# A change to a kernel

A Trainium2 kernel in raw Bass. Each change is traced through the code before it is run; then its result is given, and at the end why.

## The inputs

From the reference program:

~~~python
kernel_name = 'mk_gnn_preln_d2_gnn_r64_57b8d2'
~~~

The reference program's inputs, by name, type and shape:

~~~text
x: float32 [100000, 64]
src: int32 [25000]
dst: int32 [25000]
edge_attr_32: float32 [25000, 32]
L0_gnn_W_conv: float32 [64, 64]
L0_gnn_b_conv: float32 [64]
L0_gnn_W_res: float32 [64, 64]
L0_gnn_b_res: float32 [64]
L0_gnn_gamma: float32 [64]
L0_gnn_beta: float32 [64]
L1_gnn_W_m1: float32 [160, 80]
L1_gnn_b_m1: float32 [80]
L1_gnn_W_m2: float32 [80, 64]
L1_gnn_b_m2: float32 [64]
L1_gnn_W_c1: float32 [128, 96]
L1_gnn_b_c1: float32 [96]
L1_gnn_W_c2: float32 [96, 64]
L1_gnn_b_c2: float32 [64]
~~~

## The kernel

This version passes the check below. Parts that the changes do not touch are left out, as marked.

~~~python
from contextlib import ExitStack
import concourse.bass as bass
from concourse import mybir
F32 = mybir.dt.float32
BF16 = mybir.dt.bfloat16
I32 = mybir.dt.int32
ALU = mybir.AluOpType
ACT = mybir.ActivationFunctionType
AX = mybir.AxisListType.X
P = 128
D = 64
DE = 32
# ... lines 13 to 17 left out
R = 16
RD = R * D
K = RD // P
STEP = P * R
HALF = 512
# ... lines 23 to 27 left out
NEWTON = 10
XS = 6
CS = 3
RS = 4
MS = 8
class Stage:
    def __init__(self, sem, incs=1):
        self.sem, self.incs = sem, incs
    def after(self, step, k=None):
        return step * self.incs + (self.incs if k is None else k)
    def part(self, eng, step, k):
        if step >= 0:
            eng.wait_ge(self.sem, step * self.incs + k)
    def done(self, eng, step):
        self.part(eng, step, self.incs)
class Slots:
    def __init__(self, sems, incs=16):
        self.sems, self.incs = sems, incs
    def of(self, step):
        return self.sems[step % len(self.sems)]
    def after(self, step):
        return (step // len(self.sems) + 1) * self.incs
    def done(self, eng, step):
        if step >= 0:
            eng.wait_ge(self.of(step), self.after(step))
    def all_done(self, eng, steps):
# ... lines 54 to 60 stand in the diff
    PT = (N - NS * STEP) // R
    NG = E // EG
    assert PT * R + NS * STEP == N and PT <= P and NG == NS and PT * EJ + NG * EG == E
    assert N < 1 << 20 and NS % 2 == 0
    S = NS + 1
    G = NG + 1
    PAIRS = NS // 2 + 1
    H1, H2 = 80, 96
    with ExitStack() as ctx:
        def sb(name, shape, dt=F32):
            return ctx.enter_context(nc.sbuf_tensor(name, shape, dt))
        def pb(name):
            return ctx.enter_context(nc.psum_tensor(name, [P, 2 * HALF], F32))
        def sem(name):
            return ctx.enter_context(nc.semaphore(name))
# ... lines 76 to 80 left out
        r_rows = nc.dram_tensor("r_rows", (S, P, RD), F32).ap()
        edge_x = nc.dram_tensor("edge_x", (G, P, EC), F32).ap()
        edge_r = nc.dram_tensor("edge_r", (G, P, EC), F32).ap()
        edge_agg = nc.dram_tensor("edge_agg", (G, P, EW), F32).ap()
        prev_row = nc.dram_tensor("prev_row", (E,), F32).ap()
# ... lines 86 to 91 stand in the diff
        shift = sb("shift", [P, 1])
        bias16 = sb("bias16", [D + 1, 2, K, D], BF16)
        packed = sb("packed", [P, t["weights"].shape[1]])
        at = {}
        c0 = 0
        for name, n in PACKED:
            at[name] = packed[:, c0:c0 + n]
            c0 += n
# ... lines 100 to 103 left out
        bres2, bm1, bm2, bc1, bc2 = at["bres2"], at["bm1"][0:H1, :], at["bm2"], at["bc1"][0:H2, :], at["bc2"]
# ... lines 105 to 113 left out
        xt = [sb(f"xt{q}", [P, RD]) for q in range(XS)]
        xc = [sb(f"xc{q}", [P, RD]) for q in range(CS)]
        sq = [sb(f"sq{q}", [P, RD]) for q in range(2)]
        hT = sb("hT", [P, RD])
        rT = [sb(f"rT{q}", [P, RD]) for q in range(2)]
        rb = [sb(f"rb{q}", [P, RD]) for q in range(2)]
        cT = [sb(f"cT{b}", [H2, 2, HALF]) for b in range(2)]
        gout = [sb(f"gout{q}", [P, RD]) for q in range(2)]
        r_junk, zero = rb[0], rb[1]
        rsum = sb("rsum", [P, 2 * S])
        rsq = sb("rsq", [P, S])
        stat = sb("stat", [P, 5, 2 * R + 2 * ER])
# ... lines 126 to 147 left out
        mask = [same[0], same[1]] + [t_[:, q * EG:(q + 1) * EG] for t_ in (rb[0], rb[1], xc[0]) for q in range(2)]
# ... lines 149 to 154 left out
        ecT = [rT[0][:, q * EG:(q + 1) * EG] for q in range(2)]
        outT = [rT[1][:, q * EG:(q + 1) * EG] for q in range(2)]
        pairT = [sq[q // 2][:, (q % 2) * EG:(q % 2 + 1) * EG] for q in range(4)]
# ... lines 158 to 163 left out
        W = [pb(f"banks{i}") for i in range(4)]
        def bank(i):
            return W[i // 2][:, (i % 2) * HALF:(i % 2 + 1) * HALF]
        bank_sum = bank(3)
        s_w = sem("weights_loaded")
        s_idx = sem("edge_idx_loaded")
        s_idx2 = sem("edge_neighbours_loaded")
        s_flat = sem("dst_windows_loaded")
# ... lines 172 to 177 stand in the diff
        s_zero = sem("agg_rows_zeroed")
        s_bnd = sem("bn_vector")
        s_bnp = sem("bn_summed")
        s_fill = sem("fill_constants")
        A_x = slots("x_loaded", XS)
        A_ctr = stage("centered", 2)
        A_sq = stage("squared")
        A_ss = stage("squares_summed")
        A_inv = stage("deviations_inverted", NEWTON + 1)
        A_h = stage("h_ready")
        A_t = stage("h_transposed", 2)
        A_ht = stage("hT_copied", 2)
        A_r = stage("r_product", 2)
        A_relu = stage("r_ready", 2)
# ... lines 192 to 220 left out
        B_x = slots("rows_loaded", XS)
# ... lines 222 to 224 left out
        B_f = stage("x2_centered", 3)
        B_sq = stage("x2_squared")
        B_ss = stage("x2_squares_summed")
# ... lines 228 to 237 left out
        B_st = slots("final_rows_stored", XS)
# ... lines 239 to 265 left out
        main = NS * STEP
        def dense_rows(a, s):
            if s < NS:
                return a[s * STEP:(s + 1) * STEP, :].rearrange("(p r) d -> p (r d)", r=R)
            return a[main:N, :].rearrange("(p r) d -> p (r d)", r=R)
        def nodes_of(s):
            return P if s < NS else PT
# ... lines 273 to 278 left out
        def is_step(s):
            return 0 <= s < S
        def is_group(g):
            return 0 <= g < G
        def blocks(a, p):
            return a if p == P else a.rearrange("f (k n) -> f k n", n=P)[:, :, 0:p]
        def rows(a):
            return a.rearrange("p (r d) -> p r d", d=D)
# ... lines 287 to 294 left out
        def idx_of(a, g, j, p):
            return a[0:p, g * EJ + j:g * EJ + j + 1]
        block = ctx.enter_context(nc.Block())
        @block.sync
        def _(sp):
# ... lines 300 to 306 stand in the diff
            sp.dma_start(packed[:, :], t["weights"]).then_inc(s_w, 16)
            load_x(2)
            load_x(3)
            sp.dma_start(zero[:, 0:2 * G * EJ].bitcast(I32).rearrange("p (k n) -> p k n", k=2),
                         t["edge_idx"][:, 2:4, :]).then_inc(s_idx2, 16)
# ... lines 312 to 315 left out
            def store_r(s):
                sp.wait_ge(A_relu.sem, A_relu.after(s))
                p = nodes_of(s)
                o, i = r_rows[s], rT[s % 2][:, :]
                if p != P:
                    o, i = blocks(o, p), blocks(i, p)
                sp.dma_start(o, i).then_inc(A_st.of(s), 16)
# ... lines 323 to 327 left out
            def stash_x(n0, n1):
                for n in range(n0, n1):
                    g = group_of(n)
                    p = edges_of(g)
                    sp.wait_ge(G_x.of(n), G_x.after(n))
                    sp.dma_start(edge_x[g][0:p, :], x_ring[n % RS][0:p, :]).then_inc(X_st.of(n), 16)
            stashed = 0
            for i in range(PAIRS):
                a = 2 * i
                for s in (a + XS, a + XS + 1):
                    if is_step(s):
                        load_x(s)
                for s in (a - 2, a - 1):
                    if is_step(s):
# ... lines 342 to 347 left out
            def load_edge_x(n):
                E_ctr.done(sp, n - 4)
                sp.wait_ge(X_st.of(n), X_st.after(n))
                g = group_of(n)
                p = edges_of(g)
                sp.dma_start(xe[n % 4][0:p, :], edge_x[g][0:p, :]).then_inc(E_x.of(n), 16)
            def load_same(to, a, g, k, p0, p1, loaded):
                c = edges_of(g) * EJ
                sp.dma_start(to[p0:p1, 0:c], a[g * EG:g * EG + c].unsqueeze(0).broadcast_to([p1 - p0, c]))\
                  .then_inc(loaded.of(k), 16)
# ... lines 358 to 360 left out
            def store_edge_r(n):
# ... lines 362 to 364 left out
                sp.dma_start(edge_r[g][0:p, :], rr[n % 6][0:p, :]).then_inc(E_st.of(n), 16)
            def zero_rows(s):
                p = nodes_of(s)
                sp.dma_start(dense_rows(agg_rows, s), zero[0:p, :]).then_inc(s_zero, 16)
# ... lines 369 to 371 left out
            store_r(S - 1)
            for i in range(PAIRS + 1):
                a = 2 * i
                due = min(G, max(PAIRS + 4 * (i + 1) // 3, a + 6))
                stash_x(stashed, due)
                stashed = due
                for n in (a, a + 1):
# ... lines 379 to 382 left out
                    for z in (2 * n, 2 * n + 1):
                        if is_step(z):
# ... lines 385 to 387 left out
            def load_rows(s):
                if s < XS:
                    sp.wait_ge(A_ctr.sem, A_ctr.after(S - 1))
                B_st.done(sp, s - XS)
                p = nodes_of(s)
                sp.dma_start(xt[s % XS][0:p, :], dense_rows(x, s)).then_inc(B_x.of(s), 16)
            def load_r(s):
                if s < 2:
                    sp.wait_ge(A_rsq.sem, A_rsq.after(S - 1))
# ... lines 397 to 399 left out
                sp.dma_start(blocks(rT[s % 2][:, :], p), blocks(r_rows[s], p)).then_inc(B_r.of(s), 16)
            def store_final(s):
                sp.wait_ge(B_fin.sem, B_fin.after(s))
                p = nodes_of(s)
                sp.dma_start(dense_rows(out, s), xt[s % XS][0:p, :]).then_inc(B_st.of(s), 16)
            def load_edges(g):
                C_as.done(sp, g - 4)
                sp.wait_ge(Y_st.of(g), Y_st.after(g))
# ... lines 408 to 411 left out
                sp.dma_start(xe[g % 4][0:p, :], edge_x[g][0:p, :]).then_inc(C_ld.of(g), 16)
                sp.dma_start(rr[g % 4][0:p, :], edge_r[g][0:p, :]).then_inc(C_ld.of(g), 16)
                sp.dma_start(ga[g % 4][0:p, :], edge_agg[g][0:p, :]).then_inc(C_ld.of(g), 16)
            def load_attr(g):
# ... lines 416 to 418 left out
                sp.dma_start(attr[q:q + DE, 0:c], eaT[:, g * EG:g * EG + c]).then_inc(C_ea.of(g), 16)
            def load_prev(g):
# ... lines 421 to 423 left out
                elif g < MS:
                    sp.wait_ge(B_rt.sem, B_rt.after(S - 1))
                    sp.wait_ge(B_t.sem, B_t.after(S - 1))
                    sp.wait_ge(B_y.sem, B_y.after(S - 1))
                load_same(mask[g % MS], prev_row, g, g, 0, P, C_sm)
            def stash_agg(g0, g1):
                for g in range(g0, g1):
                    p = edges_of(g)
                    sp.wait_ge(G_a.of(g), G_a.after(g))
                    sp.dma_start(edge_agg[g][0:p, :], agg_ring[g % RS][0:p, :]).then_inc(Y_st.of(g), 16)
# ... lines 434 to 438 left out
            for s in range(4, XS):
                load_rows(s)
            for i in range(PAIRS + 1):
                a = 2 * i
                for s in (a + 2, a + 3):
                    if is_step(s):
                        load_r(s)
                if i == PAIRS - 1:
# ... lines 447 to 451 left out
                for s in (a - 2, a - 1):
                    if is_step(s):
                        store_final(s)
                    if i > 0 and is_step(s + XS):
                        load_rows(s + XS)
# ... lines 457 to 459 left out
            for i in range(PAIRS + 1):
# ... lines 461 to 471 left out
            B_st.all_done(sp, S)
            C_put.all_done(sp, G)
        @block.gpsimd
        def _(pool):
            A = nc.gpsimd
            A.memset(ident[:, :], 0.0).then_inc(s_c, 1)
            A.memset(ones[:, :], 1.0)
            A.memset(twos[:, :], 2.0)
            A.memset(ones16[:, :], 1.0)
            pool.wait_ge(s_c, 1)
            A.affine_select(out=ident[:, :], in_=ident[:, :], compare_op=ALU.not_equal, fill=1.0,
                            base=0, pattern=[[-1, P]], channel_multiplier=1).then_inc(s_c, 1)
            limit = pool.to_reg(N - 1)
            nodes = pool.to_reg(N)
            def waits_end():
                pool.reg_add(limit, nodes, -1)
            def gather(to, table, idx, signal):
                A.indirect_dma_start(to, None, table[:, :], bass.IndirectOffsetOnAxis(ap=idx, axis=0),
                                     bounds_check=limit, oob_is_err=False).then_inc(signal, 16)
            def scatter(table, idx, rows_of, signal):
                A.indirect_dma_start(table[:, :], bass.IndirectOffsetOnAxis(ap=idx, axis=0), rows_of, None,
                                     bounds_check=limit, oob_is_err=False).then_inc(signal, 16)
            def gather_x(n):
# ... lines 495 to 498 left out
                for j in range(EJ):
                    for k, idx in enumerate((dst_idx, src_idx)):
                        c = (2 * j + k) * D
                        gather(x_ring[n % RS][0:p, c:c + D], x, idx_of(idx, g, j, p), G_x.of(n))
            def put_agg(n):
# ... lines 504 to 508 left out
                for j in range(EJ):
                    scatter(agg_rows, idx_of(put_first, g, j, p), agg_of(g, p)[:, j * D:(j + 1) * D], G_p.of(n))
            def gather_agg(g):
# ... lines 512 to 514 left out
                for j in range(EJ):
                    gather(agg_ring[g % RS][0:p, j * D:(j + 1) * D], agg_rows, idx_of(src_idx, g, j, p), G_a.of(g))
            def put_final(g):
# ... lines 518 to 521 left out
                for j in range(EJ):
                    scatter(out, idx_of(put_last, g, j, p), agg_of(g, p)[:, j * D:(j + 1) * D], C_put.of(g))
# ... lines 524 to 528 left out
            pool.wait_ge(s_zero, 16 * S)
# ... lines 530 to 534 left out
            B_st.all_done(pool, S)
# ... lines 536 to 538 left out
        def _(dve):
            V = nc.vector
            def inverse_sqrt(total, tmp, n_mean, eps, done):
                v, y, a = tmp
                done(V.tensor_scalar(v, total, n_mean, eps, ALU.mult, ALU.add))
                done(V.tensor_scalar(y.bitcast(I32), v.bitcast(I32), -0.5, MAGIC, ALU.mult, ALU.add))
                for _ in range(3):
                    done(V.scalar_tensor_tensor(out=a, in0=y, scalar=-0.5, in1=y, op0=ALU.mult, op1=ALU.mult))
                    done(V.tensor_tensor(a, a, v, ALU.mult))
                    done(V.scalar_tensor_tensor(out=y, in0=a, scalar=1.5, in1=y, op0=ALU.add, op1=ALU.mult))
            def in_stage(st, step):
                k = [0]
                def done(ins):
                    k[0] += 1
                    ins.then_inc(st.sem, 1)
                    st.part(dve, step, k[0])
# ... lines 555 to 560 stand in the diff
                V.tensor_copy(bias_part[:, 0, :, :], bias_in[:, :, :]).then_inc(s_b, 1)
                dve.wait_ge(s_b, 1)
                for i in range(2):
                    V.tensor_tensor(bias_rest[:, i, :, :], bias_in[:, :, :] if i == 0 else bias_rest[:, 0, :, :],
                                    bias_part[:, i, :, :], ALU.subtract).then_inc(s_b, 1)
                    dve.wait_ge(s_b, 2 + 2 * i)
                    V.tensor_copy(bias_part[:, i + 1, :, :], bias_rest[:, i, :, :]).then_inc(s_b, 1)
                    dve.wait_ge(s_b, 3 + 2 * i)
                for i in range(3):
                    for b in range(2):
                        V.tensor_copy(bias16[32 * i:32 * i + 1, b, :, :],
                                      cols(bias_part[32 * i:32 * i + 1, i, b, :], K)).then_inc(s_b, 1)
                dve.wait_ge(s_c, 2)
                V.tensor_tensor(fold[:, :], ident[:, 0:D], ident[:, D:P], ALU.add).then_inc(s_b, 1)
            def setup_same():
# ... lines 576 to 584 left out
                V.tensor_scalar(first[:, :], same_prev, -1.0, 1.0, ALU.mult, ALU.add).then_inc(s_v, 1)
                V.scalar_tensor_tensor(out=put_first[:, :], in0=same_prev, scalar=float(BEYOND), in1=dst_idx,
                                       op0=ALU.mult, op1=ALU.add).then_inc(s_put, 1)
                V.scalar_tensor_tensor(out=put_last[:, :], in0=same_next, scalar=float(BEYOND), in1=dst_idx,
                                       op0=ALU.mult, op1=ALU.add).then_inc(s_put, 1)
# ... lines 590 to 592 left out
            def sum_squares(total, squares, squared, step, st):
                squared.done(dve, step)
                V.tensor_reduce(total, rows(squares), AX, ALU.add).then_inc(st.sem, 1)
            def invert(pair, p, c0, c1, st, sums_st, last_step):
                sums_st.done(dve, last_step)
                inverse_sqrt(stat[0:p, 1, c0:c1], tuple(stat[0:p, i, c0:c1] for i in (2, 3, 4)), 1.0 / D, LN_EPS,
                             in_stage(st, pair))
            def subtract_mean(tile, source, total, st, step, k):
                V.tensor_reduce(total, rows(source), AX, ALU.add).then_inc(st.sem, 1)
                st.part(dve, step, k)
                V.scalar_tensor_tensor(out=rows(tile), in0=per_row(total), scalar=-1.0 / D, in1=rows(source),
                                       op0=ALU.mult, op1=ALU.add).then_inc(st.sem, 1)
            def relu_scale(tile, source, deviation, st):
                V.scalar_tensor_tensor(out=tile, in0=source, scalar=0.0, in1=per_row(deviation), op0=ALU.max,
                                       op1=ALU.mult).then_inc(st.sem, 1)
            def dstat(i, s, p):
                return stat[0:p, i, (s % 2) * R:(s % 2 + 1) * R]
# ... lines 610 to 637 stand in the diff
                E_t.done(dve, n - 4)
                E_w.done(dve, n - 4)
                subtract_mean(ec[n % 4][0:p, :], xe[n % 4][0:p, :], estat(0, n, p), E_ctr, n, 1)
            def edge_score(n):
                p = edges_of(group_of(n))
                t_ = ec[n % 4][0:p, :]
                relu_scale(rows(t_), rows(t_), estat(3, n, p), E_h)
                dve.wait_ge(E_h.sem, E_h.after(n))
                E_sc.done(dve, n - 1)
                V.tensor_tensor(rows(prod[0:p, :]), side(t_, 0), side(t_, 1), ALU.mult).then_inc(E_sc.sem, 1)
                dve.wait_ge(E_sc.sem, E_sc.after(n, 1))
                E_exp.done(dve, n - 2)
                V.tensor_reduce(score[n % 2][0:p, :], rows(prod[0:p, :]), AX, ALU.add).then_inc(E_sc.sem, 1)
# ... lines 651 to 656 left out
            def edge_scan(n):
                c = edges_of(group_of(n)) * EJ
                dve.wait_ge(E_wt.sem, E_wt.after(n))
                dve.wait_ge(E_sm.of(n), E_sm.after(n))
# ... lines 661 to 663 left out
                V.tensor_tensor_scan(sums[n % 2][:, 0:c][:, ::-1], same[n % 2][0:D + 1, 0:c][:, ::-1],
                                     bank(4 + n % 2)[0:D + 1, 0:c][:, ::-1], carry,
                                     ALU.mult, ALU.add).then_inc(E_scan.sem, 1)
            def edge_finish(n):
# ... lines 668 to 672 left out
                here = rows(agg_of(g, p))
# ... lines 674 to 678 left out
            def edge_agg_r(n):
# ... lines 680 to 684 left out
                V.tensor_tensor(rows(ragg[n % 2][0:p, :]), rows(agg_of(g, p)), side(rr[n % 6][0:p, :], 0), ALU.mult)\
                 .then_inc(E_ra.sem, 1)
            for i in range(PAIRS + 2):
# ... lines 688 to 693 left out
                for n in (a, b):
                    if is_group(n - 4):
                        edge_finish(n - 4)
                    if is_group(n):
                        p = edges_of(group_of(n))
                        sum_squares(estat(1, n, p), esq[n % 2][0:p, :], E_sq, n, E_ss)
                pair = [n for n in (a, b) if is_group(n)]
                if pair:
                    invert(i, P, 2 * R, 2 * R + ER * len(pair), E_inv, E_ss, pair[-1])
# ... lines 703 to 710 left out
            def link(ins):
                c[0] += 1
                ins.then_inc(s_bnd, 1)
                dve.wait_ge(s_bnd, c[0])
            dve.wait_ge(A_relu.sem, A_relu.after(S - 1))
            dve.wait_ge(A_rsq.sem, A_rsq.after(S - 1))
# ... lines 717 to 738 left out
            def setup_fill():
# ... lines 740 to 742 left out
                dve.wait_ge(s_c, 2)
                dve.wait_ge(s_fill, 1)
                V.tensor_tensor(fill_b[0:D, 0:D], ident[0:D, 0:D], bn[0:D, 0, :], ALU.mult).then_inc(s_fill, 1)
                for k in range(2):
                    V.tensor_copy(fill_b[D:D + 1, k * D:(k + 1) * D], bn[D:D + 1, 1, :]).then_inc(s_fill, 1)
            def x2_center(s):
                p = nodes_of(s)
                here = xt[s % XS][0:p, :]
                dve.wait_ge(B_x.of(s), B_x.after(s))
                dve.wait_ge(B_rt.sem, B_rt.after(s))
                V.tensor_tensor(here, W[0][0:p, :], here, ALU.add).then_inc(B_f.sem, 1)
                dve.wait_ge(B_f.sem, B_f.after(s, 1))
# ... lines 755 to 758 left out
            def final_rows(s):
# ... lines 760 to 763 left out
                V.tensor_tensor(here, here, gout[s % 2][0:p, :], ALU.add).then_inc(B_fin.sem, 1)
            def add_h2(s):
# ... lines 766 to 768 left out
                V.tensor_tensor(here, here, xc[s % CS][0:p, :], ALU.add).then_inc(B_y.sem, 1)
            for i in range(PAIRS + 1):
                a, b = 2 * i, 2 * i + 1
                pair = [s for s in (a, b) if is_step(s)]
# ... lines 773 to 783 left out
                for s in pair:
                    p = nodes_of(s)
                    t_ = rows(xc[s % CS][0:p, :])
# ... lines 787 to 795 left out
            def scale_r(g):
                p = edges_of(g)
                here = rows(rr[g % 4][0:p, :])
                dve.wait_ge(C_ld.of(g), C_ld.after(g))
                V.tensor_tensor(here, here, cols(bn[0:p, 0, :], ER), ALU.mult).then_inc(C_ra.sem, 1)
                here = rows(ga[g % 4][0:p, :])
                V.tensor_tensor(here, here, cols(bn[0:p, 0, :], EJ), ALU.mult).then_inc(C_ra.sem, 1)
            def fill_scan(g):
                c_ = edges_of(g) * EJ
                dve.wait_ge(C_ft.sem, C_ft.after(g))
                dve.wait_ge(C_sm.of(g), C_sm.after(g))
# ... lines 807 to 809 left out
                V.tensor_tensor_scan(fillT[g % 2][0:D, 0:c_], mask[g % MS][0:D, 0:c_], bank(0)[0:D, 0:c_], carry,
                                     ALU.mult, ALU.add).then_inc(C_fs.sem, 1)
            def edge_x2(g):
# ... lines 813 to 816 left out
                subtract_mean(ec[g % 4][0:p, :], bank(1 + g % 2)[0:p, :], estat(0, g, p), C_f, g, 1)
            def edge_h2(g):
                p = edges_of(g)
                t_ = ec[g % 4][0:p, :]
                relu_scale(rows(t_), rows(t_), estat(3, g, p), C_h)
                dve.wait_ge(C_h.sem, C_h.after(g, 1))
                dve.wait_ge(C_xd.sem, C_xd.after(g))
                here = rows(agg_of(g, p))
                V.tensor_tensor(here, here, side(t_, 0), ALU.add).then_inc(C_h.sem, 1)
            def message_scan(g):
                c_ = edges_of(g) * EJ
                dve.wait_ge(C_g2.sem, C_g2.after(g))
                dve.wait_ge(C_sm.of(g), C_sm.after(g))
# ... lines 830 to 832 left out
                V.tensor_tensor_scan(pairT[g % 4][D:P, 0:c_], mask[g % MS][D:P, 0:c_], m2T[g % 2][D:P, 0:c_], carry,
                                     ALU.mult, ALU.add).then_inc(C_ms.sem, 1)
            def edge_final(g):
                p = edges_of(g)
                here = rows(agg_of(g, p))
                dve.wait_ge(C_bt.sem, C_bt.after(g // 2))
                dve.wait_ge(C_h.sem, C_h.after(g))
                V.tensor_tensor(here, side(bank(7)[0:p, :], g % 2), here, ALU.add).then_inc(C_fin.sem, 1)
# ... lines 841 to 844 left out
            for i in range(PAIRS + 3):
                a, b = 2 * i, 2 * i + 1
                pair = [g for g in (a, b) if is_group(g)]
                if is_group(a - 4):
                    message_scan(a - 4)
                if a in pair:
# ... lines 851 to 855 left out
                if b in pair:
# ... lines 857 to 862 left out
                for g in pair:
                    p = edges_of(g)
                    sum_squares(estat(1, g, p), esq[g % 2][0:p, :], C_sq, g, C_ss)
                if pair:
                    invert(i, P, 2 * R, 2 * R + ER * len(pair), C_inv, C_ss, pair[-1])
                for g in pair:
                    edge_h2(g)
                if is_group(b + 2):
                    scale_r(b + 2)
                    fill_scan(b + 2)
        @block.scalar
# ... lines 874 to 924 stand in the diff
                A.activation(esq[n % 2][0:p, :], ec[n % 4][0:p, :], ACT.Square).then_inc(st.sem, 1)
            def edge_exp(n):
                p = edges_of(group_of(n))
                act.wait_ge(E_sc.sem, E_sc.after(n))
                E_wt.done(act, n - 2)
                A.activation(weighted[n % 2][0:p, :, D], score[n % 2][0:p, :], ACT.Exp, bias=shift[0:p, :])\
                 .then_inc(E_exp.sem, 1)
            def copy_heT(n):
# ... lines 933 to 935 left out
                A.activation(blocks(heT[n % 2][:, :], p), blocks(bank(6), p), ACT.Copy).then_inc(E_tc.sem, 1)
            def relu_edges(n):
# ... lines 938 to 941 left out
                A.activation(rr[n % 6][0:p, :], bank(7)[0:p, :], ACT.Relu).then_inc(E_relu.sem, 1)
            def square_agg(n):
# ... lines 944 to 947 left out
                A.activation(aggsq[n % 2][0:p, :], agg_of(g, p), ACT.Square).then_inc(E_asq.sem, 1)
            for i in range(PAIRS + 2):
# ... lines 950 to 961 left out
            def norm_r(s):
                p = nodes_of(s)
                act.wait_ge(B_r.of(s), B_r.after(s))
                B_rt.done(act, s - 2)
                if s < 2:
                    act.wait_ge(A_rsq.sem, A_rsq.after(S - 1))
                    act.wait_ge(s_zero, 16 * S)
                A.activation(blocks(rb[s % 2][:, :], p), blocks(rT[s % 2][:, :], p), ACT.Identity,
                             bias=bn2[:, 1:2], scale=bn2[:, 0:1]).then_inc(B_rb.sem, 1)
            def gelu_c(s, b):
                p = nodes_of(s)
                act.wait_ge(B_c.sem, B_c.after(s, b + 1))
                B_o.part(act, s - 1, b + 1)
                A.activation(blocks(cT[b][:, 0, :], p), blocks(bank(4)[0:H2, :], p), ACT.Gelu, bias=bc1[:, :])
                A.activation(blocks(cT[b][:, 1, :], p), blocks(bank(5)[0:H2, :], p), ACT.Gelu, bias=bc1[:, :])\
                 .then_inc(B_cg.sem, 1)
            def gelu_out(s, b):
                p = nodes_of(s)
                c = slice(b * HALF, (b + 1) * HALF)
                act.wait_ge(B_o.sem, B_o.after(s, b + 1))
                B_fin.done(act, s - 2)
                A.activation(gout[s % 2][0:p, c], bank(6 + b)[0:p, :], ACT.Gelu).then_inc(B_og.sem, 1)
            def copy_h2T(s, b):
                p = nodes_of(s)
                c = slice(b * HALF, (b + 1) * HALF)
                act.wait_ge(B_t.sem, B_t.after(s, b + 1))
                B_c.part(act, s - 1, b + 1)
                A.activation(blocks(hT[:, c], p), blocks(W[1][:, c], p), ACT.Copy).then_inc(B_ht.sem, 1)
# ... lines 990 to 992 left out
            for i in range(PAIRS + 1):
                a, b = 2 * i, 2 * i + 1
                p, q = a - 2, a - 1
                if is_step(p):
                    copy_h2T(p, 0)
                    copy_h2T(p, 1)
                    gelu_c(p, 0)
                    gelu_c(p, 1)
                    gelu_out(p, 0)
# ... lines 1002 to 1015 stand in the diff
                if is_step(a + 2):
                    norm_r(a + 2)
                if is_step(q):
                    gelu_out(q, 1)
                if is_step(b + 2):
                    norm_r(b + 2)
            def copy_edge(g):
# ... lines 1023 to 1026 left out
                if g == 0:
                    act.wait_ge(B_ss.sem, B_ss.after(S - 1))
                A.activation(pairT[g % 4][:, 0:c], bank(3)[:, 0:c], ACT.Copy).then_inc(C_tc.sem, 1)
            def copy_dst_x2(g):
                p = edges_of(g)
                act.wait_ge(C_f.sem, C_f.after(g))
                A.activation(rows(agg_of(g, p)), side(bank(1 + g % 2)[0:p, :], 0), ACT.Copy).then_inc(C_xd.sem, 1)
            def edge_gelu1(g):
# ... lines 1035 to 1037 left out
                A.activation(m1T[g % 2][0:H1, 0:c], bank(5)[0:H1, 0:c], ACT.Gelu, bias=bm1[:, :]).then_inc(C_g1.sem, 1)
            def edge_gelu2(g):
# ... lines 1040 to 1042 left out
                A.activation(m2T[g % 2][D:P, 0:c], bank(0)[D:P, 0:c], ACT.Gelu, bias=bm2[D:P, :])\
                 .then_inc(C_g2.sem, 1)
            def edge_gelu_c(g):
# ... lines 1046 to 1048 left out
                if g == 0:
                    act.wait_ge(B_rb.sem, B_rb.after(S - 1))
                A.activation(ecT[g % 2][0:H2, 0:c], bank(4)[0:H2, 0:c], ACT.Gelu, bias=bc1[:, :])\
                 .then_inc(C_cg.sem, 1)
            def pair_gelu_out(k):
# ... lines 1054 to 1056 left out
                A.activation(outT[k % 2][0:w, 0:c], bank(6)[0:w, 0:c], ACT.Gelu, bias=bc2[0:w, :])\
                 .then_inc(C_og.sem, 1)
            for i in range(PAIRS + 3):
# ... lines 1060 to 1080 left out
                    copy_dst_x2(b)
                if is_group(u):
                    pair_gelu_out(u // 2)
                if is_group(q):
                    edge_gelu2(q)
# ... lines 1086 to 1093 stand in the diff
                p = nodes_of(s)
                for i in range(4):
# ... lines 1096 to 1101 stand in the diff
                pe.wait_ge(A_ht.sem, A_ht.after(s, b + 1))
# ... lines 1103 to 1115 stand in the diff
                pe.wait_ge(E_w.sem, E_w.after(n))
                E_scan.done(pe, n - 2)
                for j in range(EJ):
                    ins = T.transpose(bank(4 + n % 2)[0:D + 1, j:p * EJ:EJ], weighted[n % 2][0:p, j, :],
                                      ident[0:p, 0:p])
                ins.then_inc(E_wt.sem, 1)
            def conv_product(n):
                p = edges_of(group_of(n))
                pe.wait_ge(E_scan.sem, E_scan.after(n))
                E_f.part(pe, n - 2, 3)
                if n < 2:
                    pe.wait_ge(A_ht.sem, A_ht.after(S - 1))
                for j in range(EJ):
                    ins = T.matmul(bank(n % 2)[0:p, j * (D + 1):(j + 1) * (D + 1)], sums[n % 2][:, j:p * EJ:EJ],
                                   wconv[:, :], start=(j == 0), stop=(j == EJ - 1))
                ins.then_inc(E_acc.sem, 1)
            def transpose_edges(n):
# ... lines 1133 to 1135 left out
                for j in range(EJ):
                    ins = T.transpose(bank(6)[:, j * P:j * P + p], ec[n % 4][0:p, j * P:(j + 1) * P], ident[0:p, 0:p])
                ins.then_inc(E_t.sem, 1)
            def edge_r_product(n):
# ... lines 1140 to 1142 left out
                for j in range(EJ):
                    T.matmul(bank(7)[0:p, j * P:(j + 1) * P], heT[n % 2][:, j * P:j * P + p], wres2[:, :],
                             start=(j == 0), stop=False)
                T.matmul(bank(7)[0:p, :], ones16[:, 0:p], b_res, start=False, stop=True).then_inc(E_r.sem, 1)
            def edge_stats(n):
# ... lines 1148 to 1151 left out
                if n == 0:
                    pe.wait_ge(A_relu.sem, A_relu.after(S - 1))
                T.matmul(bank_sum[:, 0:EW], ones[0:p, :], agg_of(g, p), start=(n == 0), stop=False)
                T.matmul(bank_sum[:, EW:2 * EW], twos[0:p, :], ragg[n % 2][0:p, :], start=False, stop=False)
                pe.wait_ge(E_asq.sem, E_asq.after(n))
                T.matmul(bank_sum[:, EW:2 * EW], ones[0:p, :], aggsq[n % 2][0:p, :], start=False, stop=(n == G - 1))\
                 .then_inc(E_stat.sem, 1)
            for i in range(PAIRS + 2):
# ... lines 1160 to 1179 left out
            T.matmul(bank(4)[:, 0:P], ones[:, :], bnz[:, :, :].rearrange("p a d -> p (a d)"),
                     start=True, stop=True).then_inc(s_bnp, 1)
            def transpose_r(s):
                p = nodes_of(s)
                pe.wait_ge(B_rb.sem, B_rb.after(s))
                B_f.part(pe, s - 1, 1)
                if s == 0:
                    pe.wait_ge(E_f.sem, E_f.after(G - 1))
                for k in range(K):
                    ins = T.transpose(W[0][0:p, k * P:(k + 1) * P], rb[s % 2][:, k * P:k * P + p], ident[:, :])
                ins.then_inc(B_rt.sem, 1)
            def transpose_h2(s, b):
                pe.wait_ge(B_h.sem, B_h.after(s))
                B_ht.part(pe, s - 1, b + 1)
# ... lines 1194 to 1196 left out
            def c_product(s, b):
# ... lines 1198 to 1203 left out
                for i in range(2):
                    ins = T.matmul(blocks(bank(4 + i)[0:H2, :], p), wc1_node[i * D:i * D + D, :],
                                   blocks(hT[i * D:i * D + D, b * HALF:(b + 1) * HALF], p), start=True, stop=True)
                ins.then_inc(B_c.sem, 1)
            def out_product(s, b):
# ... lines 1209 to 1215 left out
                T.matmul(to[0:p, :], ones16[:, 0:p], b_out, start=False, stop=True).then_inc(B_o.sem, 1)
# ... lines 1217 to 1240 left out
            def fill_transpose(g):
                p = edges_of(g)
                C_fs.done(pe, g - 1)
                if g == 0:
                    pe.wait_ge(B_f.sem, B_f.after(S - 1, 1))
                for j in range(EJ):
                    ins = T.transpose(bank(0)[0:D, j:p * EJ:EJ], agg_of(g, p)[:, j * D:(j + 1) * D], ident[0:p, 0:p])
                ins.then_inc(C_ft.sem, 1)
            def sum_edges(g):
# ... lines 1250 to 1253 left out
                pe.wait_ge(C_ld.of(g), C_ld.after(g))
                if g == 0:
                    pe.wait_ge(B_ht.sem, B_ht.after(S - 1))
# ... lines 1257 to 1262 left out
                for j in range(EJ):
                    ins = T.matmul(to[:, j * P:(j + 1) * P], fillT[g % 2][0:D + 1, j:p * EJ:EJ], fill_b[:, :],
                                   start=False, stop=(j == EJ - 1))
                ins.then_inc(C_as.sem, 1)
            def transpose_pair(g):
# ... lines 1268 to 1270 left out
                if g == 0:
                    pe.wait_ge(B_ht.sem, B_ht.after(S - 1))
                for j in range(EJ):
                    ins = T.transpose(bank(3)[:, j:p * EJ:EJ], ec[g % 4][0:p, j * P:(j + 1) * P], ident[0:p, 0:p])
                ins.then_inc(C_t.sem, 1)
            def message1(g):
                c = edges_of(g) * EJ
                k = (g % 4) * DE
                pe.wait_ge(C_ea.of(g), C_ea.after(g))
                C_g1.done(pe, g - 1)
                if g == 0:
                    pe.wait_ge(B_cg.sem, B_cg.after(S - 1))
# ... lines 1283 to 1298 left out
            def pair_out(k):
                C_og.done(pe, k - 1)
                if k == 0:
                    pe.wait_ge(B_og.sem, B_og.after(S - 1))
                for g in range(2 * k, min(2 * k + 2, G)):
# ... lines 1304 to 1306 left out
                    ins = T.matmul(bank(6)[h:h + D, 0:c], wc2[:, :], ecT[g % 2][0:H2, 0:c], start=True, stop=True)
                ins.then_inc(C_o.sem, 1)
            def pair_back(k):
# ... lines 1310 to 1313 left out
                if k == 0:
                    pe.wait_ge(B_og.sem, B_og.after(S - 1))
                for j in range(EJ):
                    ins = T.transpose(bank(7)[0:p, j * P:j * P + w], outT[k % 2][0:w, j:c:EJ], ident[0:w, 0:w])
                ins.then_inc(C_bt.sem, 1)
# ... lines 1319 to 1323 left out
            for i in range(PAIRS + 3):
# ... lines 1325 to 1358 left out
PACKED = (("wres2", 128), ("wc1_node", 96), ("wc1", 96), ("wm2", 128), ("wconv", 65), ("wc2", 64), ("wm1", 80),
          ("wm1_edge", 80), ("bres2", 1), ("bm1", 1), ("bm2", 1), ("bc1", 1), ("bc2", 1), ("bn_in", 128),
          ("bias_in", 128))
def packed_weights(a):
    import numpy as np
    out = {name: np.zeros((P, n), np.float32) for name, n in PACKED}
    for h in (slice(0, D), slice(D, P)):
        out["wres2"][h, h] = a["L0_gnn_W_res"]
        out["wc1_node"][h, :] = a["L1_gnn_W_c1"][0:D]
        out["bres2"][h, 0] = a["L0_gnn_b_res"]
# ... lines 1369 to 1380 left out
    out["bm2"][D:P, 0] = a["L1_gnn_b_m2"]
    out["bc1"][0:96, 0] = a["L1_gnn_b_c1"]
    out["bn_in"][:, 0:D] = a["L0_gnn_gamma"]
    out["bn_in"][:, D:2 * D] = a["L0_gnn_beta"]
    for p in (0, 32, 64):
# ... lines 1386 to 1391 stand in the diff
    G = -(-E // EG)
    mark = np.full(1, -1, np.int32)
    pad = np.concatenate([mark, dst, mark]).astype(np.int32)
    four = np.zeros((4, G * EG), np.int32)
    four[0, :E], four[1, :E], four[2, :E], four[3, :E] = src, dst, pad[0:E], pad[2:E + 2]
    idx = np.zeros((P, 4, G, EJ), np.int32)
    main = (G - 1) * EG
    idx[:, :, :G - 1] = four[:, :main].reshape(4, G - 1, P, EJ).transpose(2, 0, 1, 3)
    rest = four[:, main:E].reshape(4, -1, EJ)
    idx[:rest.shape[1], :, G - 1] = rest.transpose(1, 0, 2)
    windows = np.stack([pad[k:E + k].reshape(FP, FC) for k in range(3)], axis=1)
    return idx.reshape(P, 4, G * EJ), windows
_INS = ["x", "src", "dst", "edge_attr_32", "L0_gnn_W_conv", "L0_gnn_b_conv", "L0_gnn_W_res", "L0_gnn_b_res",
        "L0_gnn_gamma", "L0_gnn_beta", "L1_gnn_W_m1", "L1_gnn_b_m1", "L1_gnn_W_m2", "L1_gnn_b_m2",
        "L1_gnn_W_c1", "L1_gnn_b_c1", "L1_gnn_W_c2", "L1_gnn_b_c2"]
def kernel(**inputs):
    import numpy as np
    import concourse.bacc as bacc
# ... lines 1410 to 1415 stand in the diff
    for name, a in laid.items():
        a = np.ascontiguousarray(a)
        arrays[f"in_{name}"] = a
        aps[name] = nc.dram_tensor(f"in_{name}", a.shape, mybir.dt.from_np(a.dtype), kind="ExternalInput").ap()
    out = nc.dram_tensor("out_0", arrays["in_x"].shape, F32, kind="ExternalOutput").ap()
# ... lines 1421 to 1423 left out
~~~

## The check

Each version is built for the chip and then run in the instruction-level simulator with its race detector on. The run must end, and the outputs must be finite and agree with the reference within bounds. A version can fail by a data race, a semaphore race, a deadlock, NaN or inf, wrong values, a read of memory that it has not written, or a refusal by the build. The simulator fills memory that was never written with NaN and refuses most reads of bytes that still belong to an earlier tile.

## Change 1, to the kernel above

~~~diff
--- before.py
+++ after.py
@@ -54,7 +54,7 @@
         for s in range(max(0, steps - len(self.sems)), steps):
             self.done(eng, s)
 def program(nc, t, out):
-    x, eaT = t["x"], t["edge_attr_t"]
+    x, xT, eaT = t["x"], t["x_t"], t["edge_attr_t"]
     N = x.shape[0]
     E = eaT.shape[1]
     NS = N // STEP
@@ -86,6 +86,7 @@
         next_row = nc.dram_tensor("next_row", (E,), F32).ap()
         ident = sb("ident", [P, P])
         fold = sb("fold", [P, D])
+        less_mean = sb("less_mean", [P, P])
         ones = sb("ones", [P, P])
         twos = sb("twos", [P, P])
         ones16 = sb("ones16", [D + 1, P], BF16)
@@ -172,6 +173,7 @@
         s_same = sem("same_rows_stored")
         s_c = sem("pool_constants")
         s_m = sem("vector_memsets")
+        s_lm = sem("less_mean_ready")
         s_v = sem("vector_setup")
         s_b = sem("vector_bias_parts")
         s_put = sem("put_indices_ready")
@@ -300,7 +302,7 @@
             def load_x(s):
                 A_ctr.done(sp, s - XS)
                 p = nodes_of(s)
-                sp.dma_start(xt[s % XS][0:p, :], dense_rows(x, s)).then_inc(A_x.of(s), 16)
+                sp.dma_start(blocks(xt[s % XS][:, :], p), blocks(xT[s], p)).then_inc(A_x.of(s), 16)
             sp.dma_start(edge_idx[:, :, :], t["edge_idx"][:, 0:2, :]).then_inc(s_idx, 16)
             load_x(0)
             load_x(1)
@@ -555,6 +557,9 @@
                 return done
             V.memset(bias16[:, :, :, :], 0.0)
             V.memset(stat[:, :, :], 1.0)
+            for h in range(2):
+                V.memset(less_mean[h * D:(h + 1) * D, h * D:(h + 1) * D], -1.0 / D)
+                V.memset(less_mean[h * D:(h + 1) * D, (1 - h) * D:(2 - h) * D], 0.0)
             V.memset(shift[:, :], -SHIFT).then_inc(s_m, 1)
             def setup_weights():
                 dve.wait_ge(s_w, 16)
@@ -610,28 +615,21 @@
             def estat(i, g, p):
                 return stat[0:p, i, 2 * R + (g % 2) * ER:2 * R + (g % 2 + 1) * ER]
             dve.wait_ge(s_m, 1)
-            def center(s):
-                p = nodes_of(s)
-                dve.wait_ge(A_x.of(s), A_x.after(s))
+            dve.wait_ge(s_c, 2)
+            V.tensor_tensor(less_mean[:, :], less_mean[:, :], ident[:, :], ALU.add).then_inc(s_lm, 1)
+            def node_h(s):
+                p = nodes_of(s)
+                c0 = (s % 2) * R
+                sum_squares(dstat(1, s, p), sq[s % 2][0:p, :], A_sq, s, A_ss)
+                invert(s, p, c0, c0 + R, A_inv, A_ss, s)
                 A_t.done(dve, s - CS)
-                A_sq.done(dve, s - 2)
-                subtract_mean(xc[s % CS][0:p, :], xt[s % XS][0:p, :], dstat(0, s, p), A_ctr, s, 1)
-            for i in range(PAIRS):
-                pair = [s for s in (2 * i, 2 * i + 1) if is_step(s)]
-                for s in pair:
-                    center(s)
-                if i == 4:
+                relu_scale(rows(xc[s % CS][0:p, :]), rows(W[2 + s % 2][0:p, :]), dstat(3, s, p), A_h)
+            for s in range(S):
+                node_h(s)
+                if s == 4:
+                    setup_weights()
+                if s == 8:
                     setup_same()
-                for s in pair:
-                    p = nodes_of(s)
-                    sum_squares(dstat(1, s, p), sq[s % 2][0:p, :], A_sq, s, A_ss)
-                invert(i, nodes_of(pair[-1]), 0, R * len(pair), A_inv, A_ss, pair[-1])
-                for s in pair:
-                    p = nodes_of(s)
-                    t_ = rows(xc[s % CS][0:p, :])
-                    relu_scale(t_, t_, dstat(3, s, p), A_h)
-                if i == 2:
-                    setup_weights()
             def edge_center(n):
                 p = edges_of(group_of(n))
                 dve.wait_ge(E_x.of(n), E_x.after(n))
@@ -874,51 +872,44 @@
         def _(act):
             A = nc.scalar
             act.wait_ge(s_w, 16)
-            def square(s, ready, summed, st):
+            def square(s, centered, ready, summed, st):
                 p = nodes_of(s)
                 ready.done(act, s)
                 summed.done(act, s - 2)
-                A.activation(sq[s % 2][0:p, :], xc[s % CS][0:p, :], ACT.Square).then_inc(st.sem, 1)
-            def copy_hT(s, ready, taken, st):
-                p = nodes_of(s)
-                for b in range(2):
-                    c = slice(b * HALF, (b + 1) * HALF)
-                    ready.part(act, s, b + 1)
-                    taken.part(act, s - 1, b + 1)
-                    src_bank = W[0] if st is A_ht else W[1]
-                    A.activation(blocks(hT[:, c], p), blocks(src_bank[:, c], p), ACT.Copy).then_inc(st.sem, 1)
-            def relu_r(s):
-                p = nodes_of(s)
+                A.activation(sq[s % 2][0:p, :], centered[0:p, :], ACT.Square).then_inc(st.sem, 1)
+            def copy_hT(s, b):
+                p = nodes_of(s)
+                c = slice(b * HALF, (b + 1) * HALF)
+                A_t.part(act, s, b + 1)
+                A_r.done(act, s - 1)
+                A.activation(blocks(hT[:, c], p), blocks(W[0][:, c], p), ACT.Copy).then_inc(A_ht.sem, 1)
+            def relu_r(s, b):
+                p = nodes_of(s)
+                c = slice(b * HALF, (b + 1) * HALF)
                 A_st.done(act, s - 2)
                 A_rsq.done(act, s - 2)
-                for b in range(2):
-                    c = slice(b * HALF, (b + 1) * HALF)
-                    act.wait_ge(A_r.sem, A_r.after(s, b + 1))
-                    A.activation(blocks(rT[s % 2][:, c], p), blocks(W[1][:, c], p), ACT.Relu, bias=bres2[:, :],
-                                 accum_out=rsum[:, 2 * s + b:2 * s + b + 1]).then_inc(A_relu.sem, 1)
+                act.wait_ge(A_r.sem, A_r.after(s, b + 1))
+                A.activation(blocks(rT[s % 2][:, c], p), blocks(W[1][:, c], p), ACT.Relu, bias=bres2[:, :],
+                             accum_out=rsum[:, 2 * s + b:2 * s + b + 1]).then_inc(A_relu.sem, 1)
             def square_r(s):
                 p = nodes_of(s)
                 act.wait_ge(A_relu.sem, A_relu.after(s))
                 A_rsq.done(act, s - 1)
                 A.activation(blocks(r_junk[:, :], p), blocks(rT[s % 2][:, :], p), ACT.Square,
                              accum_out=rsq[:, s:s + 1]).then_inc(A_rsq.sem, 1)
-            for i in range(PAIRS + 1):
-                a, b = 2 * i, 2 * i + 1
-                if is_step(a - 2):
-                    copy_hT(a - 2, A_t, A_r, A_ht)
-                if is_step(a):
-                    square(a, A_ctr, A_ss, A_sq)
-                if is_step(a - 2):
-                    relu_r(a - 2)
-                if is_step(b):
-                    square(b, A_ctr, A_ss, A_sq)
-                if is_step(a - 1):
-                    copy_hT(a - 1, A_t, A_r, A_ht)
-                if is_step(a - 2):
-                    square_r(a - 2)
-                if is_step(a - 1):
-                    relu_r(a - 1)
-                    square_r(a - 1)
+            for s in range(-1, S + 2):
+                if is_step(s - 1):
+                    copy_hT(s - 1, 0)
+                if is_step(s - 2):
+                    relu_r(s - 2, 1)
+                if is_step(s - 1):
+                    copy_hT(s - 1, 1)
+                if is_step(s - 2):
+                    square_r(s - 2)
+                if is_step(s + 1):
+                    square(s + 1, W[2 + (s + 1) % 2], A_ctr, A_ss, A_sq)
+                if is_step(s - 1):
+                    relu_r(s - 1, 0)
             def edge_square(n, p, ready, summed, st):
                 ready.done(act, n)
                 summed.done(act, n - 2)
@@ -1002,14 +993,14 @@
                 if is_step(q):
                     copy_h2T(q, 0)
                 if is_step(a):
-                    square(a, B_f, B_ss, B_sq)
+                    square(a, xc[a % CS], B_f, B_ss, B_sq)
                 if is_step(p):
                     gelu_out(p, 1)
                 if is_step(q):
                     copy_h2T(q, 1)
                     gelu_c(q, 0)
                 if is_step(b):
-                    square(b, B_f, B_ss, B_sq)
+                    square(b, xc[b % CS], B_f, B_ss, B_sq)
                 if is_step(q):
                     gelu_c(q, 1)
                     gelu_out(q, 0)
@@ -1086,8 +1077,7 @@
         @block.tensor
         def _(pe):
             T = nc.tensor
-            pe.wait_ge(s_c, 2)
-            pe.wait_ge(s_w, 16)
+            pe.wait_ge(s_lm, 1)
             b_res = bias16[:, 0, :, :].rearrange("p r d -> p (r d)")
             b_out = bias16[:, 1, :, :].rearrange("p r d -> p (r d)")
             def transpose_h(s, b, to, st):
@@ -1096,6 +1086,16 @@
                     c = (4 * b + i) * P
                     ins = T.transpose(to[:, c:c + p], xc[s % CS][0:p, c:c + P], ident[0:p, 0:p])
                 ins.then_inc(st.sem, 1)
+            def center(s):
+                p = nodes_of(s)
+                pe.wait_ge(A_x.of(s), A_x.after(s))
+                A_h.done(pe, s - 2)
+                for b in range(2):
+                    for i in range(4):
+                        c = (4 * b + i) * P
+                        ins = T.matmul(W[2 + s % 2][0:p, c:c + P], xt[s % XS][:, c:c + p], less_mean[:, :],
+                                       start=(i == 0), stop=(i == 3))
+                    ins.then_inc(A_ctr.sem, 1)
             def r_product(s, b):
                 p = nodes_of(s)
                 c = slice(b * HALF, (b + 1) * HALF)
@@ -1103,13 +1103,19 @@
                 A_relu.part(pe, s - 1, b + 1)
                 T.matmul(blocks(W[1][:, c], p), wres2[:, :], blocks(hT[:, c], p), start=True, stop=True)\
                  .then_inc(A_r.sem, 1)
-            for s in range(S):
-                pe.wait_ge(A_h.sem, A_h.after(s))
-                for b in range(2):
-                    A_ht.part(pe, s - 1, b + 1)
-                    transpose_h(s, b, W[0], A_t)
-                for b in range(2):
-                    r_product(s, b)
+            for s in range(-1, S + 1):
+                if is_step(s - 1):
+                    pe.wait_ge(A_h.sem, A_h.after(s - 1))
+                    for b in range(2):
+                        A_ht.part(pe, s - 2, b + 1)
+                        transpose_h(s - 1, b, W[0], A_t)
+                if is_step(s + 1):
+                    center(s + 1)
+                if s == 0:
+                    pe.wait_ge(s_w, 16)
+                if is_step(s - 1):
+                    for b in range(2):
+                        r_product(s - 1, b)
             pe.wait_ge(s_b, 12)
             def transpose_weighted(n):
                 p = edges_of(group_of(n))
@@ -1386,6 +1392,13 @@
         out["bias_in"][p, 0:D] = a["L0_gnn_b_res"]
         out["bias_in"][p, D:2 * D] = a["L1_gnn_b_c2"]
     return np.concatenate([out[name] for name, _ in PACKED], axis=1)
+def node_layout(x):
+    import numpy as np
+    steps = -(-len(x) // STEP)
+    pad = np.zeros((steps * STEP, D), np.float32)
+    pad[:len(x)] = x
+    pad = pad.reshape(steps, P, K, 2, D).transpose(0, 3, 4, 2, 1)
+    return pad.reshape(steps, P, RD)
 def edge_layout(src, dst):
     import numpy as np
     E = len(src)
@@ -1410,6 +1423,7 @@
     from concourse.bass_utils import run_bass_kernel_spmd as run
     nc = bacc.Bacc("TRN2", target_bir_lowering=False, num_devices=1)
     laid = {"x": np.asarray(inputs["x"]), "edge_attr_t": np.asarray(inputs["edge_attr_32"]).T}
+    laid["x_t"] = node_layout(laid["x"])
     laid["weights"] = packed_weights({name: np.asarray(inputs[name]) for name in _INS[4:]})
     laid["edge_idx"], laid["dst_windows"] = edge_layout(np.asarray(inputs["src"]), np.asarray(inputs["dst"]))
     arrays, aps = {}, {}
~~~

### Trace

1. The hunks, in order.
- `program`: adds the DRAM input `xT`.
- Allocations: `less_mean` [128,128] fp32 in SBUF (512 bytes a partition) and the semaphore `s_lm`.
- sync `load_x`: `xt` is filled from `xT[s]` through `blocks`.
- vector set-up: four memsets of `less_mean`, then `less_mean + ident`, incrementing `s_lm`.
- vector node phase: `center` goes; `node_h(s)` runs per step and reads `W[2 + s % 2]`; `setup_weights` and `setup_same` move to s = 4 and s = 8.
- scalar: `square` takes its source; `copy_hT` and `relu_r` take a half `b`; the loop is re-pipelined over -1..S+1. Phase B passes `xc[...]`.
- tensor: the first waits become `s_lm`; a new `center` writes `W[2 + s % 2]`; the loop runs -1..S.
- host: `node_layout` and `laid["x_t"]`.

2. Layout. `pad.reshape(steps, P, K, 2, D).transpose(0, 3, 4, 2, 1)` puts node group n, row r = 2k+h, feature d at partition 64h+d, column 128k+n. The row layout has the same element at partition n, column 128k+64h+d. `center` with c = (4b+i)·128 takes `xt[..][:, c:c+p]` as lhsT, so the output at [n, c+64h'+d'] sums over (h,d) against `less_mean`. That matrix is -1/64 in the diagonal blocks, 0 elsewhere, plus the identity, so the output is x minus its own row's mean. c runs 0, 128, .., 896, all eight blocks.
In the last step p = PT, the DMA fills columns 0..PT-1 of each block on all 128 partitions, and the matmul reads exactly those. Host rows main + 16n + r agree with `dense_rows`. The shape (S,128,1024) follows from ceil(N/STEP) = NS+1. No unwritten byte is read.

3. `less_mean` and `ident`. The four memsets start at partitions 0 and 64. `s_m` rides on the later `shift` memset, and the Trainium skill's TensorE page calls VectorE a strict FIFO, so `dve.wait_ge(s_m, 1)` covers them. `dve.wait_ge(s_c, 2)` covers the affine_select. Both inputs of the add start at partition 0.
The tensor engine lost `pe.wait_ge(s_c, 2)`: is `ident` still ordered before its transposes? Pool raises s_c to 2, the vector engine waits for it, its add raises `s_lm`, and `pe.wait_ge(s_lm, 1)` follows. That chain orders it. `packed` is first read in r_product(0), at loop s = 1, after `pe.wait_ge(s_w, 16)` at s = 0.

4. PSUM accumulate bits. Four matmuls fill one 512-column bank, with `start=(i == 0)` only. As the Trainium skill's PSUM page says, the first clears the bank's bits over the written quadrants; the others find clear bits on their own 128 columns and overwrite. All four cover the same p partitions. Each half of W is one bank. Correct.

5. Banks of W[2] and W[3]. Step s: tensor writes, scalar `square` reads, vector `relu_scale` reads. `ready.done(act, s)` waits A_ctr ≥ 2s+2, both halves. The vector engine reaches `relu_scale` after A_ss(s), which needs A_sq(s), so the scalar read has ended before the vector read begins. `A_h.done(pe, s - 2)` guards the rewrite: center(2) waits A_h ≥ 1. Two different steps use different W. No bank collision.
At the end the tensor engine waits A_h ≥ S for transpose(S-1), so later edge transposes into banks 4 to 7 follow all node-phase reads.

6. Operand legality. `relu_scale` has one PSUM input and one SBUF input. `square` reads 1024 fp32 from PSUM, within the ScalarE page's 4K limit. The advanced page allows several banks in one instruction. The matmul has K = 128, M = p, N = 128, fp32 output. All legal.

7. `xt` reuse. load_x(6) waits A_ctr ≥ 2, set by the last matmul of center(0); the skill says matmuls complete in order. The A_x wait in center(s) is also past before load_x(s+6) can increment the same semaphore, so that semaphore has no race. `load_rows` waits A_ctr.after(S-1). Any edge buffers laid over `xt` are in left-out lines; the vector and scalar engines each pass A_ctr(S-1), directly or through A_sq, before their edge loops.

8. `stat`. invert(s) uses step s, and inverse_sqrt has 2+9 = 11 instructions, equal to NEWTON+1; the values s·11+k are reached one at a time. Could invert(2) overwrite row 3 while relu_scale(0) reads it? A_h(0) precedes center(2), which precedes A_sq(2), which the vector engine has awaited. Closed by `A_h.done(pe, s - 2)`.
The dropped `A_sq.done(dve, s - 2)` protected `xc` against the scalar read; `square` no longer reads `xc` in this phase. The remaining reader, the transpose, is held by `A_t.done(dve, s - CS)`.

9. Pipeline, first trips. Tensor -1: center(0); 0: center(1); 1: transpose(0), center(2), r_product(0). Scalar -1: square(0); 0: square(1); 1: copy_hT(0,0), copy_hT(0,1), square(2), relu_r(0,0). Vector: h(0) after square(0), which lets transpose(0) and center(2) run. r_product(0,0) needs A_ht ≥ 1, already issued. No cycle.

10. Middle trip, with the strengthened wait `A_r.done(act, s - 1)`. At scalar trip 10, copy_hT(9,0) needs both halves of r_product(8). Its second half needs A_ht(8,2) and A_relu(7,2), both issued at scalar trip 9. It also needs A_t(9,1): A_h(9) comes from square(9) at trip 8. square(11) needs center(11), which needs A_h(9) and transpose(9), whose half 1 needs A_ht(8,2). All come from earlier work.
The orders (s,0), (s,1) of A_ht and A_relu are kept: relu_r(8,1) precedes relu_r(9,0).

11. rT and the sync queue. relu_r(s,0) waits A_st(s-2). Before store_r(a-2), sync waits in that trip only for center(a) and center(a+1). No deadlock.

12. Last trips. Tensor S: transpose(S-1), r_product(S-1). Scalar S: copy_hT(S-1, both), square_r(S-2), relu_r(S-1,0); S+1: relu_r(S-1,1), square_r(S-1). A_relu ends at 2S, as `A_relu.after(S - 1)` expects.

13. Moved set-up. `setup_same` at s = 8 runs whenever S ≥ 9, the same condition as pair 4. Its body and its buffers are partly left out; by that point node_h(8) depends on no store later than those of earlier sync trips. `setup_weights` keeps its twelve s_b increments. Phase B callers of `square` pass `xc[a % CS]` and `xc[b % CS]`; `copy_hT` has no remaining old-style caller printed. The SBUF growth is small and the total cannot be formed.

14. Weighing. No fault was found in layout, ordering or progress. The riskiest new access is the tensor engine's rewrite of `W[2 + s % 2]` behind scalar and vector reads, closed by `A_h.done(pe, s - 2)`. The residue is unseen overlay lines and semaphore totals. The forecast is a pass.

Verdict before the run: it passes the check (chance of passing: 88 in 100).

### Result

The version passed the check.

## Why change 1 passed

A near version failed with a data race:

~~~text
RaceCondition: Single-core race (core 0)
WRITE(less_mean) without proper synchronization with prior op WRITE(less_mean) which is Pool instruction #9, but this WRITE is only synchronized with Pool instructions through #4.
Prior Instruction I-1619 :  PL Memset out=[dt.float32@less_mean_set:[[128, 128], [1, 128]]] mode=Const constant=0 
Current Instruction I-1620 :  PL Memset out=[dt.float32@less_mean_set:[[128, 64], [1, 64]]] mode=Const constant=3162505216 
~~~

From that version to this one:

~~~diff
--- before.py
+++ after.py
@@ -481,7 +481,4 @@
             A.memset(twos[:, :], 2.0)
             A.memset(ones16[:, :], 1.0)
-            A.memset(less_mean[:, :], 0.0)
-            for h in range(2):
-                A.memset(less_mean[h * D:(h + 1) * D, h * D:(h + 1) * D], -1.0 / D)
             pool.wait_ge(s_c, 1)
             A.affine_select(out=ident[:, :], in_=ident[:, :], compare_op=ALU.not_equal, fill=1.0,
@@ -561,4 +558,7 @@
             V.memset(bias16[:, :, :, :], 0.0)
             V.memset(stat[:, :, :], 1.0)
+            for h in range(2):
+                V.memset(less_mean[h * D:(h + 1) * D, h * D:(h + 1) * D], -1.0 / D)
+                V.memset(less_mean[h * D:(h + 1) * D, (1 - h) * D:(2 - h) * D], 0.0)
             V.memset(shift[:, :], -SHIFT).then_inc(s_m, 1)
             def setup_weights():
~~~

The set-up of `less_mean` is the tight place. Four memsets on the vector engine cover disjoint 64 by 64 quarters: columns `h * D:(h + 1) * D` get -1/64, and `V.memset(less_mean[h * D:(h + 1) * D, (1 - h) * D:(2 - h) * D], 0.0)` zeroes only the rest. No memset rewrites another's bytes, so they need no order among themselves. The add that reads them follows `dve.wait_ge(s_m, 1)`.

The near version cleared the whole tile on Pool with `A.memset(less_mean[:, :], 0.0)` and then rewrote two quarters with no wait between. The message names that pair: I-1619 is the [128,128] zero memset, I-1620 a 64 by 64 memset whose constant 3162505216 is the bit pattern of -1/64. Its offset is not printed; the next instruction id makes h = 0 likely.

The rule is in the message: the second write is synchronized with Pool only through #4, not #9. The GPSIMD page agrees that consecutive Pool instructions are no barrier between cores. Counting from the start partition, h = 0 stays on the same cores, while h = 1 puts core 0 on partitions 64 to 79, which core 4 had cleared. That is a chip hazard, not run.

The trace in hindsight. The forecast was right. No step's conclusion proves false, but one sentence of step 5 is too broad: "Two different steps use different W" holds only for steps of different parity, neighbouring ones among them, since s and s + 2 share `W[2 + s % 2]`, and `A_h.done(pe, s - 2)` orders those. Step 12 also leaves relu_r(S-2,1) out of scalar trip S. Step 3 decided the critical place by ordering the memsets before the add, but it never stated that the four quarters are disjoint, the property the near run shows to matter. Its FIFO argument is thin: the page gives queue order, while the wait is met by a later memset; the simulator accepted it, and that settles nothing about the chip. Recounts hold: 11 inverse-root increments, 12 on s_b, and, apart from that omission, the trips of steps 9 to 12. Steps 7 and 13 rested partly on left-out lines for overlays and `setup_same`; the result settles those doubts for the simulator.

To carry over. When a constant tile is built from several unsynchronized memsets, check whether any write overlaps an earlier one. On Pool, a full clear followed by a partial rewrite needs a wait or an explicit drain between them, while disjoint memsets on the vector engine, as here, need only the wait before their reader.
